# Graph edge-message layer with node MLP, residual add and layer normalisation

A Trainium2 kernel in raw Bass, and a series of changes to it. Each change is traced through the code, then its result is given.

The kernel walks 104 groups of 512 destination-sorted edges in 26 steps of four groups. For each group the Pool queue gathers source rows, the tensor engine transposes them and forms edge pre-activations from a 96-node window, and a one-hot matmul sums messages into PSUM, which the vector engine adds into `macc` and `dacc`. After each step `close_slab` hands 120 finished columns to `mslab` and shifts the accumulators. The node layers of the previous slab then run between the groups, `normalize` writes `y_sb`, and the sync queue stores it. Each engine has its own program, semaphore counts order them, and a general path runs if `flag` finds an edge outside its window.

## The reference

~~~python
import numpy as np
import jax
import jax.numpy as jnp
def _softmax(x, axis=-1):
    return jax.nn.softmax(x, axis=axis)
def _gelu(x):
    return jax.nn.gelu(x, approximate=True)
def _silu(x):
    return jax.nn.silu(x)
def _sigmoid(x):
    return jax.nn.sigmoid(x)
def _layernorm(x, axis=-1, eps=1e-05):
    m = jnp.mean(x, axis=axis, keepdims=True)
    v = jnp.var(x, axis=axis, keepdims=True)
    return (x - m) / jnp.sqrt(v + eps)
def _scatter_add(tgt, idx, src, axis=0):
    return tgt.at[idx].add(src)
def _segment_sum(src, seg, n):
    return jax.ops.segment_sum(src, seg, n)
kernel_name = 'mk_gnn_resnorm_d1_gnn_r32_450faa'
def setup_inputs(seed: int=0):
    np.random.seed(seed)
    _w = jnp.asarray
    def _rec_inputs():
        import jax
        import jax.numpy as jnp
        _gk = jax.random.key(seed)
        x = -0.000202 + 1 * jax.random.normal(jax.random.fold_in(_gk, 1), (3125, 128), jnp.float32)
        _s = jax.random.randint(jax.random.fold_in(_gk, 2), (25000,), 0, 3125, jnp.int32)
        _d = jax.random.randint(jax.random.fold_in(_gk, 3), (25000,), 0, 3125, jnp.int32)
        _loop = jnp.arange(3125, dtype=jnp.int32)
        src = jnp.concatenate([_s, _d, _loop])
        dst = jnp.concatenate([_d, _s, _loop])
        _o = jnp.argsort(dst, stable=True)
        src = src[_o]
        dst = dst[_o]
        edge_attr_32 = -5.3897e-05 + 0.999841 * jax.random.normal(jax.random.fold_in(_gk, 12), (53125, 32), jnp.float32)
        return (x, src, dst, edge_attr_32)
    x, src, dst, edge_attr_32 = _rec_inputs()
    def _L0_gnn_setup():
        import jax, jax.numpy as jnp
        import numpy as np
        N = 50000
        E = 25000
        DN = 128
        DE = 32
        BN = 128
        H = 128
        DO = 128
        SLOPE = 0.2
        def _lrelu(x):
            return jax.nn.leaky_relu(x, SLOPE)
        key = jax.random.key(seed)
        ks = jax.random.split(key, 30)
        def w(k, i, o):
            return jax.random.normal(k, (i, o), jnp.float32) / np.float32(np.sqrt(i))
        def b(k, o):
            return jax.random.normal(k, (o,), jnp.float32) * 0.01
        node_feat = jax.random.normal(ks[0], (N, DN), jnp.float32)
        e_feat = jax.random.normal(ks[1], (E, DE), jnp.float32)
        src = jax.random.randint(ks[2], (E,), 0, N)
        dst = jax.random.randint(ks[3], (E,), 0, N)
        return {'node_feat': node_feat, 'e_feat': e_feat, 'src': src, 'dst': dst, 'We': w(ks[4], DE, BN), 'be': b(ks[5], BN), 'Ws': w(ks[6], DN, BN), 'bs': b(ks[7], BN), 'Wd': w(ks[8], DN, BN), 'bd': b(ks[9], BN), 'T1': w(ks[10], BN, BN), 'tb1': b(ks[11], BN), 'T2': w(ks[12], BN, BN), 'tb2': b(ks[13], BN), 'Wpd': w(ks[14], DN, H), 'bpd': b(ks[15], H), 'Wpe': w(ks[16], BN, H), 'bpe': b(ks[17], H), 'P1': w(ks[18], H, H), 'pb1': b(ks[19], H), 'P2': w(ks[20], H, H), 'pb2': b(ks[21], H), 'P3': w(ks[22], H, DO), 'pb3': b(ks[23], DO)}
    _L0_gnn_all = _L0_gnn_setup()
    _L0_gnn_in = {k: v for k, v in _L0_gnn_all.items() if k in ('We', 'be', 'Ws', 'bs', 'Wd', 'bd', 'T1', 'tb1', 'T2', 'tb2', 'Wpd', 'bpd', 'Wpe', 'bpe', 'P1', 'pb1', 'P2', 'pb2', 'P3', 'pb3')}
    del _L0_gnn_all
    return {'x': x, 'src': src, 'dst': dst, 'edge_attr_32': edge_attr_32, 'L0_gnn_We': _L0_gnn_in['We'], 'L0_gnn_be': _L0_gnn_in['be'], 'L0_gnn_Ws': _L0_gnn_in['Ws'], 'L0_gnn_bs': _L0_gnn_in['bs'], 'L0_gnn_Wd': _L0_gnn_in['Wd'], 'L0_gnn_bd': _L0_gnn_in['bd'], 'L0_gnn_T1': _L0_gnn_in['T1'], 'L0_gnn_tb1': _L0_gnn_in['tb1'], 'L0_gnn_T2': _L0_gnn_in['T2'], 'L0_gnn_tb2': _L0_gnn_in['tb2'], 'L0_gnn_Wpd': _L0_gnn_in['Wpd'], 'L0_gnn_bpd': _L0_gnn_in['bpd'], 'L0_gnn_Wpe': _L0_gnn_in['Wpe'], 'L0_gnn_bpe': _L0_gnn_in['bpe'], 'L0_gnn_P1': _L0_gnn_in['P1'], 'L0_gnn_pb1': _L0_gnn_in['pb1'], 'L0_gnn_P2': _L0_gnn_in['P2'], 'L0_gnn_pb2': _L0_gnn_in['pb2'], 'L0_gnn_P3': _L0_gnn_in['P3'], 'L0_gnn_pb3': _L0_gnn_in['pb3']}
def reference(x, src, dst, edge_attr_32, L0_gnn_We, L0_gnn_be, L0_gnn_Ws, L0_gnn_bs, L0_gnn_Wd, L0_gnn_bd, L0_gnn_T1, L0_gnn_tb1, L0_gnn_T2, L0_gnn_tb2, L0_gnn_Wpd, L0_gnn_bpd, L0_gnn_Wpe, L0_gnn_bpe, L0_gnn_P1, L0_gnn_pb1, L0_gnn_P2, L0_gnn_pb2, L0_gnn_P3, L0_gnn_pb3):
    import jax
    import jax.numpy as jnp
    def _L0_gnn_ref(node_feat, e_feat, src, dst, We, be, Ws, bs, Wd, bd, T1, tb1, T2, tb2, Wpd, bpd, Wpe, bpe, P1, pb1, P2, pb2, P3, pb3):
        import jax, jax.numpy as jnp
        import numpy as np
        N = 50000
        E = 25000
        DN = 128
        DE = 32
        BN = 128
        H = 128
        DO = 128
        SLOPE = 0.2
        def _lrelu(x):
            return jax.nn.leaky_relu(x, SLOPE)
        n = node_feat.shape[0]
        e_in = e_feat @ We + be + (node_feat[src] @ Ws + bs) + (node_feat[dst] @ Wd + bd)
        e_emb = _lrelu(e_in @ T1 + tb1) @ T2 + tb2
        message = jax.ops.segment_sum(e_emb, dst, num_segments=n)
        h = node_feat @ Wpd + bpd + (message @ Wpe + bpe)
        h = _lrelu(h) @ P1 + pb1
        h = _lrelu(h) @ P2 + pb2
        out = _lrelu(h) @ P3 + pb3
        return out
    x = _layernorm(x + _L0_gnn_ref(x, edge_attr_32, src, dst, L0_gnn_We, L0_gnn_be, L0_gnn_Ws, L0_gnn_bs, L0_gnn_Wd, L0_gnn_bd, L0_gnn_T1, L0_gnn_tb1, L0_gnn_T2, L0_gnn_tb2, L0_gnn_Wpd, L0_gnn_bpd, L0_gnn_Wpe, L0_gnn_bpe, L0_gnn_P1, L0_gnn_pb1, L0_gnn_P2, L0_gnn_pb2, L0_gnn_P3, L0_gnn_pb3), axis=-1)
    return x
_drawn_inputs = setup_inputs
def setup_inputs(seed=0):
    import zlib
    import numpy as np
    out = dict(_drawn_inputs(seed))
    spreads = {}
    factors = {'L0_gnn_be': 5.778,
     'L0_gnn_bs': 6.138,
     'L0_gnn_bd': 6.043,
     'L0_gnn_tb1': 7.046,
     'L0_gnn_tb2': 3.825,
     'L0_gnn_bpd': 64.0,
     'L0_gnn_bpe': 64.0,
     'L0_gnn_pb1': 54.045,
     'L0_gnn_pb2': 33.854,
     'L0_gnn_pb3': 23.27}
    for name, (base, spread) in spreads.items():
        noise = np.random.default_rng([zlib.crc32(name.encode()), seed]).standard_normal(out[name].shape)
        drawn = base * np.exp(spread * noise) if base else spread * noise
        out[name] = jnp.asarray(drawn.astype(out[name].dtype))
    for name, factor in factors.items():
        out[name] = (out[name] * factor).astype(out[name].dtype)
    return out
~~~

## The kernel

This version passes the check below.

~~~python
from contextlib import ExitStack
import concourse.bass as bass
from concourse import mybir
F32 = mybir.dt.float32
I32 = mybir.dt.int32
ALU = mybir.AluOpType
ACT = mybir.ActivationFunctionType
AX = mybir.AxisListType
P = 128
NODES, EDGES, EDIM = 3125, 53125, 32
TILES = 4
GROUPS = 4
GROUP = TILES * P
STEPS = -(-EDGES // (GROUPS * GROUP))
NG = STEPS * GROUPS
SHIFT = 30
WIN = 96
SLAB = GROUPS * SHIFT
SPAN = SLAB - SHIFT + WIN
LEFT = NG // 2 * SHIFT + WIN // 2 - (NG + 1) * GROUP * NODES // (2 * EDGES)
SLABS = STEPS + 1
COLS = SLABS * SLAB
SLOPE = 0.2
EPS = 1e-5
CHUNK = 512
NCH = -(-COLS // CHUNK)
assert NODES + LEFT < SHIFT * (NG - 1) + WIN and NODES + LEFT < COLS
W_NAMES = ["WsT", "WdT", "T1", "T2T", "Wpe", "Wpd", "P1", "P2", "P3"]
B_NAMES = ["be", "bs", "bd", "tb2", "bpd", "bpe", "pb1", "pb2"]
def gnn_resnorm(nc, x, xT, srcT, dstT, eT, weights, WeT, bcols, brows, out):
    with ExitStack() as ctx:
        def sb(name, shape, dt=F32):
            return ctx.enter_context(nc.sbuf_tensor(name, shape, dt))
        def psum(name, shape):
            return ctx.enter_context(nc.psum_tensor(name, shape, F32))
        def sem(name):
            return ctx.enter_context(nc.semaphore(name))
        w_sb = sb("w_sb", [P, len(W_NAMES), P])
        wet_sb = sb("wet_sb", [P, EDIM])
        bc_sb = sb("bc_sb", [P, len(B_NAMES)])
        br_sb = sb("br_sb", [1, 2, P])
        xwin = sb("xwin", [P, GROUPS, WIN])
        xslab = sb("xslab", [P, SLAB])
        dst_i = sb("dst_i", [P, NG * TILES], I32)
        dst_f = sb("dst_f", [P, NG * TILES])
        rel = sb("rel", [P, NG, TILES])
        base_f = sb("base_f", [P, NG, TILES])
        bad = sb("bad", [P, NG * TILES])
        badsum = sb("badsum", [P, 1])
        flag = sb("flag", [1, 1], I32)
        iota_f = sb("iota_f", [P, CHUNK])
        ident = sb("ident", [P, P])
        ones = sb("ones", [P, P])
        bsum = sb("bsum", [P, 2])
        hbias = sb("hbias", [P, 1])
        eps_sb = sb("eps_sb", [P, 1])
        w_src = sb("w_src", [P, P])
        w_dst = sb("w_dst", [P, P])
        w_msg = sb("w_msg", [P, P])
        c_rows = sb("c_rows", [P, P])
        deg_w = sb("deg_w", [1, P])
        idx = sb("idx", [P, 2, 2 * TILES], I32)
        xg = sb("xg", [P, GROUPS, TILES, P])
        xgt = sb("xgt", [P, 2, GROUP])
        oh = sb("oh", [P, GROUPS, TILES, WIN])
        ohsum = sb("ohsum", [P, GROUPS, WIN])
        lhs = sb("lhs", [P, GROUPS, GROUP])
        rhs = sb("rhs", [P, GROUPS, P])
        h_low = sb("h_low", [P, 2, GROUP])
        h_sb = sb("h_sb", [P, 2, GROUP])
        macc = sb("macc", [P, SPAN])
        dacc = sb("dacc", [1, SPAN])
        mslab = sb("mslab", [P, SLAB])
        dslab = sb("dslab", [1, SLAB])
        hid_in = sb("hid_in", [P, 3, SLAB])
        hid = sb("hid", [P, 3, SLAB])
        stats = sb("stats", [SLAB, 6])
        mv = sb("mv", [SLAB, 2])
        sd = sb("sd", [SLAB, 1])
        rstd = sb("rstd", [SLAB, 1])
        y_raw = sb("y_raw", [SLAB, P])
        y_sb = sb("y_sb", [SLAB, P])
        gidx = sb("gidx", [P, 2, TILES], I32)
        gdst = sb("gdst", [P, TILES])
        gpre = sb("gpre", [P, P])
        goh = sb("goh", [P, CHUNK])
        mfull = sb("mfull", [P, NCH * CHUNK])
        dfull = sb("dfull", [1, NCH * CHUNK])
        ps_x = psum("ps_x", [P, 2, GROUP])
        ps_oh = psum("ps_oh", [P, GROUP])
        ps_h = psum("ps_h", [P, 2, GROUP])
        ps_m = psum("ps_m", [P, 2, GROUP // 2])
        ps_w = psum("ps_w", [P, GROUP])
        ps_l = psum("ps_l", [P, GROUP])
        w_in, dst_in, b_in = sem("w_in"), sem("dst_in"), sem("b_in")
        xwin_in = [sem(f"xwin_in{g}") for g in range(GROUPS)]
        xslab_in = sem("xslab_in")
        iota_done = sem("iota_done")
        ident_zero, ident_done, ones_done = sem("ident_zero"), sem("ident_done"), sem("ones_done")
        bias_done = sem("bias_done")
        setup_mm, setup_copied = sem("setup_mm"), sem("setup_copied")
        rel_step, bad_done, flag_mm, flag_done = sem("rel_step"), sem("bad_done"), sem("flag_mm"), sem("flag_done")
        acc_clear = sem("acc_clear")
        idx_in = [sem(f"idx_in{h}") for h in range(2)]
        gathered = [sem(f"gathered{g}") for g in range(GROUPS)]
        e_in = [sem(f"e_in{g}") for g in range(GROUPS)]
        xg_turned, xg_copied = sem("xg_turned"), sem("xg_copied")
        oh_ready, ohsum_ready = sem("oh_ready"), sem("ohsum_ready")
        oh_turned, oh_copied = sem("oh_turned"), sem("oh_copied")
        win_mm, win_ready = sem("win_mm"), sem("win_ready")
        pre_done, h_scaled, h_ready = sem("pre_done"), sem("h_scaled"), sem("h_ready")
        seg_done, m_added = sem("seg_done"), sem("m_added")
        acc_moved, slab_ready = sem("acc_moved"), sem("slab_ready")
        layer_mm, layer_biased, layer_act = sem("layer_mm"), sem("layer_biased"), sem("layer_act")
        stats_done, var_done, sd_done, rstd_done = sem("stats_done"), sem("var_done"), sem("sd_done"), sem("rstd_done")
        y_ready, y_out = sem("y_ready"), sem("y_out")
        g_in, g_gath, g_turned, g_copied = sem("g_in"), sem("g_gath"), sem("g_turned"), sem("g_copied")
        g_pre, g_added, g_h = sem("g_pre"), sem("g_added"), sem("g_h")
        g_dst, g_oh, g_mm, g_acc = sem("g_dst"), sem("g_oh"), sem("g_mm"), sem("g_acc")
        g_clear = sem("g_clear")
        def W(name):
            return w_sb[:, W_NAMES.index(name), :]
        def B(name, n=1):
            k = B_NAMES.index(name)
            return bc_sb[:, k:k + n]
        def wait(eng, s, value):
            if not isinstance(value, int) or value > 0:
                eng.wait_ge(s, value)
        block = ctx.enter_context(nc.Block())
        @block.sync
        def _(sp):
            def load_idx(i, half):
                for g in (2 * half, 2 * half + 1):
                    wait(sp, gathered[g], 16 * TILES * i)
                c = (i * (GROUPS * TILES)) + half * 2 * TILES
                sp.dma_start(idx[:, half, :], srcT[:, bass.ds(c, 2 * TILES)]).then_inc(idx_in[half], 16)
            def load_xslab(s, col):
                wait(sp, layer_mm, s * 4)
                sp.dma_start(xslab[:, :], xT[:, bass.ds(col, SLAB)]).then_inc(xslab_in, 16)
            def load_group(i, g):
                n = i * GROUPS + g
                wait(sp, win_mm, n - GROUPS + 1)
                sp.dma_start(xwin[:, g, :], xT[:, bass.ds(i * SLAB + g * SHIFT, WIN)]).then_inc(xwin_in[g], 16)
                wait(sp, pre_done, n - GROUPS + 1)
                sp.dma_start(lhs[WIN:P, g, :], eT[n]).then_inc(e_in[g], 16)
            def store(s):
                sp.wait_ge(y_ready, s + 1)
                sp.dma_start(out[bass.ds(s * SLAB, SLAB), :], y_sb[:, :]).then_inc(y_out, 16)
            load_idx(0, 0)
            load_idx(0, 1)
            sp.dma_start(w_sb[:, :, :], weights).then_inc(w_in, 16)
            sp.dma_start(dst_i[:, :], dstT).then_inc(dst_in, 16)
            sp.dma_start(wet_sb[:, :], WeT).then_inc(b_in, 16)
            sp.dma_start(bc_sb[:, :], bcols).then_inc(b_in, 16)
            sp.dma_start(br_sb[:, :, :], brows).then_inc(b_in, 16)
            def step(i, first, last):
                if not first:
                    load_xslab(i - 1, (i - 1) * SLAB)
                for g in range(GROUPS):
                    load_group(i, g)
                    if g >= 2 and not last:
                        load_idx(i + 1, g - 2)
            step(0, True, False)
            with sp.Fori(1, STEPS - 1) as i:
                step(i, False, False)
                store(i - 1)
            step(STEPS - 1, False, True)
            for s in range(STEPS - 2, SLABS):
                if s >= STEPS - 1:
                    load_xslab(s, s * SLAB)
                store(s)
            sp.wait_ge(y_out, 16 * SLABS)
            sp.wait_ge(flag_done, 1)
            wrong = sp.value_load(flag[0:1, 0:1], min_val=0, max_val=EDGES)
            with sp.If(wrong > 0):
                with sp.Fori(0, NG) as n:
                    sp.wait_ge(g_mm, n * (TILES * NCH))
                    sp.wait_ge(g_dst, n)
                    sp.dma_start(gidx[:, 0, :], srcT[:, bass.ds(n * TILES, TILES)]).then_inc(g_in, 16)
                    sp.dma_start(gidx[:, 1, :], dstT[:, bass.ds(n * TILES, TILES)]).then_inc(g_in, 16)
                    sp.dma_start(lhs[WIN:P, 0, :], eT[n]).then_inc(g_in, 16)
                with sp.Fori(0, SLABS) as s:
                    load_xslab(s + SLABS, s * SLAB)
                    sp.wait_ge(y_ready, s + SLABS + 1)
                    sp.dma_start(out[bass.ds(s * SLAB, SLAB), :], y_sb[:, :]).then_inc(y_out, 16)
                sp.wait_ge(y_out, 32 * SLABS)
        @block.gpsimd
        def _(pool):
            bound, zero = pool.alloc_register("bound"), pool.alloc_register("nothing")
            pool.reg_mov(zero, 0)
            def gather(i, g):
                n = i * GROUPS + g
                wait(pool, xg_turned, n - GROUPS + 1)
                if g % 2 == 0:
                    pool.wait_ge(idx_in[g // 2], (i + 1) * 16)
                pool.reg_add(bound, zero, NODES - 1)
                for j in range(TILES):
                    col = (g % 2) * TILES + j
                    pool.indirect_dma_start(
                        out=xg[:, g, j, :], out_offset=None, in_=x[:, :],
                        in_offset=bass.IndirectOffsetOnAxis(ap=idx[:, g // 2, col:col + 1], axis=0),
                        bounds_check=bound, oob_is_err=True).then_inc(gathered[g], 16)
            pool.iota(iota_f[:, :], [[1, CHUNK]], base=0, channel_multiplier=0,
                      allow_small_or_imprecise_dtypes=True).then_inc(iota_done, 1)
            pool.iota(base_f[:, :, :], [[SHIFT, NG], [0, TILES]], base=0, channel_multiplier=0,
                      allow_small_or_imprecise_dtypes=True).then_inc(iota_done, 1)
            pool.memset(ident[:, :], 0.0).then_inc(ident_zero, 1)
            pool.wait_ge(ident_zero, 1)
            pool.affine_select(out=ident[:, :], in_=ident[:, :], compare_op=ALU.not_equal, fill=1.0,
                               base=0, pattern=[[-1, P]], channel_multiplier=1).then_inc(ident_done, 1)
            for g in range(GROUPS):
                gather(0, g)
            with pool.Fori(1, STEPS) as i:
                for g in range(GROUPS):
                    gather(i, g)
            pool.wait_ge(flag_done, 1)
            wrong = pool.value_load(flag[0:1, 0:1], min_val=0, max_val=EDGES)
            with pool.If(wrong > 0):
                with pool.Fori(0, NG) as n:
                    pool.wait_ge(g_in, (n + 1) * 48)
                    pool.wait_ge(g_turned, n * TILES)
                    pool.reg_add(bound, zero, NODES - 1)
                    for side in range(2):
                        for j in range(TILES):
                            pool.indirect_dma_start(
                                out=xg[:, side, j, :], out_offset=None, in_=x[:, :],
                                in_offset=bass.IndirectOffsetOnAxis(ap=gidx[:, side, j:j + 1], axis=0),
                                bounds_check=bound, oob_is_err=True).then_inc(g_gath, 16)
        @block.tensor
        def _(pe):
            pe.wait_ge(w_in, 16)
            pe.wait_ge(b_in, 48)
            pe.wait_ge(bias_done, 1)
            pe.wait_ge(ones_done, 1)
            pe.matmul(ps_x[:, 0, 0:P], W("WsT"), W("T1"), start=True, stop=True).then_inc(setup_mm, 1)
            pe.matmul(ps_x[:, 0, P:2 * P], W("WdT"), W("T1"), start=True, stop=True).then_inc(setup_mm, 1)
            pe.matmul(ps_x[:, 0, 2 * P:3 * P], W("T2T"), W("Wpe"), start=True, stop=True).then_inc(setup_mm, 1)
            pe.matmul(ps_x[:, 1, 0:P], bsum[:, 1:2].to_broadcast([P, P]), W("T1"), start=True, stop=False)
            pe.matmul(ps_x[:, 1, 0:P], ones[0:1, :], br_sb[0:1, 0, :], start=False, stop=True).then_inc(setup_mm, 1)
            pe.matmul(ps_x[0:1, 1, P:2 * P], B("tb2"), W("Wpe"), start=True, stop=True).then_inc(setup_mm, 1)
            pe.matmul(ps_h[WIN:P, 0, 0:P], wet_sb[:, :], W("T1"), start=True, stop=True).then_inc(setup_mm, 1)
            pe.wait_ge(bad_done, 1)
            pe.matmul(ps_m[0:1, 0, 0:1], badsum[:, :], ones[:, 0:1], start=True, stop=True).then_inc(flag_mm, 1)
            pe.wait_ge(flag_done, 1)
            pe.wait_ge(setup_copied, 9)
            pe.wait_ge(ident_done, 1)
            def window(i, g):
                n = i * GROUPS + g
                wait(pe, win_ready, n)
                pe.wait_ge(xwin_in[g], (i + 1) * 16)
                pe.matmul(ps_w[0:WIN, 0:P], xwin[:, g, :], w_dst[:, :],
                          start=True, stop=True).then_inc(win_mm, 1)
            def turn(i, g):
                n = i * GROUPS + g
                pe.wait_ge(oh_ready, n + 1)
                wait(pe, oh_copied, n)
                for j in range(TILES):
                    mm = pe.transpose(ps_oh[0:WIN, j * P:(j + 1) * P], oh[:, g, j, :], ident[:, :])
                mm.then_inc(oh_turned, 1)
                pe.wait_ge(gathered[g], (i + 1) * (16 * TILES))
                wait(pe, xg_copied, n - 1)
                for j in range(TILES):
                    mm = pe.transpose(ps_x[:, g % 2, j * P:(j + 1) * P], xg[:, g, j, :], ident[:, :])
                mm.then_inc(xg_turned, 1)
            def pre(i, g):
                n = i * GROUPS + g
                pe.wait_ge(xg_copied, n + 1)
                pe.wait_ge(oh_copied, n + 1)
                pe.wait_ge(win_ready, n + 1)
                pe.wait_ge(e_in[g], (i + 1) * 16)
                wait(pe, h_ready, n - 1)
                for j in range(TILES):
                    c = slice(j * P, (j + 1) * P)
                    pe.matmul(ps_h[:, g % 2, c], xgt[:, g % 2, c], w_src[:, :], start=True, stop=False)
                    mm = pe.matmul(ps_h[:, g % 2, c], lhs[:, g, c], rhs[:, g, :], start=False, stop=True)
                mm.then_inc(pre_done, 1)
            def seg(i, g):
                n = i * GROUPS + g
                pe.wait_ge(h_ready, n + 1)
                pe.wait_ge(ohsum_ready, n + 1)
                wait(pe, m_added, n)
                for j in range(TILES):
                    pe.matmul(ps_m[:, 0, 0:WIN], h_sb[:, g % 2, j * P:(j + 1) * P], oh[:, g, j, :],
                              start=(j == 0), stop=(j == TILES - 1))
                pe.matmul(ps_m[0:1, 1, 0:WIN], ones[:, 0:1], ohsum[:, g, :],
                          start=True, stop=True).then_inc(seg_done, 1)
            def layer(s, k):
                o = ps_l[:, 0:SLAB]
                if k == 0:
                    wait(pe, y_ready, s)
                    pe.wait_ge(slab_ready, s + 1)
                    pe.wait_ge(xslab_in, s * 16 + 16)
                    pe.matmul(o, W("Wpd"), xslab[:, :], start=True, stop=False)
                    pe.matmul(o, w_msg[:, :], mslab[:, :], start=False, stop=False)
                    pe.matmul(o, deg_w[0:1, :], dslab[0:1, :], start=False, stop=True).then_inc(layer_mm, 1)
                elif k < 3:
                    pe.wait_ge(layer_act, s * 3 + k)
                    pe.matmul(o, W(f"P{k}"), hid[:, k - 1, :], start=True, stop=True).then_inc(layer_mm, 1)
                else:
                    pe.wait_ge(layer_act, s * 3 + 3)
                    o = ps_l[0:SLAB, 0:P]
                    pe.matmul(o, hid[:, 2, :], W("P3"), start=True, stop=False)
                    pe.matmul(o, ones[0:1, 0:SLAB], br_sb[0:1, 1, :], start=False, stop=False)
                    pe.matmul(o, xslab[:, :], ident[:, :], start=False, stop=True).then_inc(layer_mm, 1)
            def step(i, first):
                for g in range(GROUPS):
                    window(i, g)
                    turn(i, g)
                    if g >= 2 and not first:
                        layer(i - 1, 2 * (g - 2))
                    if g >= 1:
                        pre(i, g - 1)
                    elif not first:
                        pre(i - 1, GROUPS - 1)
                    if g >= 2 and not first:
                        layer(i - 1, 2 * (g - 2) + 1)
                    if g >= 2:
                        seg(i, g - 2)
                    elif not first:
                        seg(i - 1, g + GROUPS - 2)
            step(0, True)
            with pe.Fori(1, STEPS) as i:
                step(i, False)
            pre(STEPS - 1, GROUPS - 1)
            seg(STEPS - 1, GROUPS - 2)
            seg(STEPS - 1, GROUPS - 1)
            for s in range(STEPS - 1, SLABS):
                for k in range(4):
                    layer(s, k)
            wrong = pe.value_load(flag[0:1, 0:1], min_val=0, max_val=EDGES)
            with pe.If(wrong > 0):
                with pe.Fori(0, NG) as n:
                    pe.wait_ge(g_gath, (n + 1) * (32 * TILES))
                    pe.wait_ge(g_in, (n + 1) * 48)
                    for j in range(TILES):
                        m = n * TILES + j
                        pe.wait_ge(g_copied, m)
                        pe.transpose(ps_x[:, 0, 0:P], xg[:, 0, j, :], ident[:, :])
                        pe.transpose(ps_x[:, 0, P:2 * P], xg[:, 1, j, :], ident[:, :]).then_inc(g_turned, 1)
                        pe.wait_ge(g_copied, m + 1)
                        pe.matmul(ps_h[:, 0, 0:P], xgt[:, 0, 0:P], w_src[:, :], start=True, stop=False)
                        pe.matmul(ps_h[:, 0, 0:P], xgt[:, 0, P:2 * P], w_dst[:, :], start=False, stop=False)
                        pe.matmul(ps_h[:, 0, 0:P], lhs[WIN:P, 0, j * P:(j + 1) * P], rhs[WIN:P, 0, :],
                                  start=False, stop=True).then_inc(g_pre, 1)
                        pe.wait_ge(g_h, m + 1)
                        for c in range(NCH):
                            k = m * NCH + c
                            pe.wait_ge(g_oh, k + 1)
                            pe.wait_ge(g_acc, k)
                            pe.matmul(ps_x[:, 1, :], h_sb[:, 0, 0:P], goh[:, :], start=True, stop=True)
                            pe.matmul(ps_h[0:1, 1, :], ones[:, 0:1], goh[:, :], start=True,
                                      stop=True).then_inc(g_mm, 1)
                with pe.Fori(0, SLABS) as s:
                    for k in range(4):
                        layer(s + SLABS, k)
        @block.scalar
        def _(act):
            def copy_x(i, g):
                n = i * GROUPS + g
                act.wait_ge(xg_turned, n + 1)
                wait(act, pre_done, n - 1)
                act.activation(xgt[:, g % 2, :], ps_x[:, g % 2, :], ACT.Copy).then_inc(xg_copied, 1)
            def scale(i, g):
                n = i * GROUPS + g
                act.wait_ge(pre_done, n + 1)
                wait(act, h_ready, n - 1)
                act.activation(h_low[:, g % 2, :], ps_h[:, g % 2, :], ACT.Copy, scale=SLOPE).then_inc(h_scaled, 1)
            def layer_out(s, k):
                act.wait_ge(layer_mm, s * 4 + (k + 1))
                b = [hbias[:, :], B("pb1"), B("pb2")][k]
                act.activation(hid_in[:, k, :], ps_l[:, 0:SLAB], ACT.Identity,
                               bias=b).then_inc(layer_biased, 1)
            def deviation(s):
                act.wait_ge(var_done, s + 1)
                act.activation(sd[:, :], mv[:, 1:2], ACT.Sqrt, bias=eps_sb[0:SLAB, :]).then_inc(sd_done, 1)
            def step(i, first):
                for g in range(GROUPS):
                    copy_x(i, g)
                    if g >= 2 and not first:
                        layer_out(i - 1, 2 * (g - 2))
                    if g >= 1:
                        scale(i, g - 1)
                    elif not first:
                        scale(i - 1, GROUPS - 1)
                    if g == 2 and not first:
                        layer_out(i - 1, 1)
                if not first:
                    deviation(i - 1)
            act.wait_ge(bias_done, 3)
            step(0, True)
            with act.Fori(1, STEPS) as i:
                step(i, False)
            scale(STEPS - 1, GROUPS - 1)
            for s in range(STEPS - 1, SLABS):
                for k in range(3):
                    layer_out(s, k)
                deviation(s)
            act.wait_ge(flag_done, 1)
            wrong = act.value_load(flag[0:1, 0:1], min_val=0, max_val=EDGES)
            with act.If(wrong > 0):
                with act.Fori(0, NG * TILES) as m:
                    act.wait_ge(g_turned, m + 1)
                    act.activation(xgt[:, 0, 0:2 * P], ps_x[:, 0, 0:2 * P], ACT.Copy).then_inc(g_copied, 1)
                with act.Fori(0, SLABS) as s:
                    for k in range(3):
                        layer_out(s + SLABS, k)
                    deviation(s + SLABS)
        @block.vector
        def _(dve):
            dve.memset(ones[:, :], 1.0).then_inc(ones_done, 1)
            dve.memset(eps_sb[:, :], EPS)
            dve.memset(macc[:, :], 0.0).then_inc(acc_clear, 1)
            dve.memset(dacc[:, :], 0.0).then_inc(acc_clear, 1)
            dve.wait_ge(b_in, 48)
            dve.tensor_tensor(bsum[:, 0:1], B("be"), B("bs"), ALU.add).then_inc(setup_copied, 1)
            dve.wait_ge(setup_copied, 1)
            dve.tensor_tensor(bsum[:, 1:2], bsum[:, 0:1], B("bd"), ALU.add).then_inc(bias_done, 1)
            dve.tensor_tensor(hbias[:, :], B("bpd"), B("bpe"), ALU.add).then_inc(bias_done, 2)
            dve.wait_ge(dst_in, 16)
            dve.tensor_scalar(dst_f[:, :], dst_i[:, :], float(LEFT), None, ALU.add).then_inc(rel_step, 1)
            dve.wait_ge(rel_step, 1)
            dve.wait_ge(iota_done, 2)
            relv = rel[:, :, :].rearrange("p n j -> p (n j)")
            dve.tensor_tensor(relv, dst_f[:, :], base_f[:, :, :].rearrange("p n j -> p (n j)"),
                              ALU.subtract).then_inc(rel_step, 1)
            dve.wait_ge(rel_step, 2)
            dve.tensor_scalar(bad[:, :], relv, 0.0, None, ALU.is_lt).then_inc(rel_step, 1)
            dve.wait_ge(rel_step, 3)
            dve.scalar_tensor_tensor(out=bad[:, :], in0=relv, scalar=float(WIN - 1), in1=bad[:, :],
                                     op0=ALU.is_gt, op1=ALU.add).then_inc(rel_step, 1)
            dve.wait_ge(rel_step, 4)
            dve.tensor_reduce(badsum[:, :], bad[:, :], AX.X, ALU.add).then_inc(bad_done, 1)
            dve.wait_ge(setup_mm, 6)
            dve.tensor_copy(w_src[:, :], ps_x[:, 0, 0:P]).then_inc(setup_copied, 1)
            dve.tensor_copy(w_dst[:, :], ps_x[:, 0, P:2 * P]).then_inc(setup_copied, 1)
            dve.tensor_copy(w_msg[:, :], ps_x[:, 0, 2 * P:3 * P]).then_inc(setup_copied, 1)
            dve.tensor_copy(c_rows[:, :], ps_x[:, 1, 0:P]).then_inc(setup_copied, 1)
            dve.tensor_copy(deg_w[0:1, :], ps_x[0:1, 1, P:2 * P]).then_inc(setup_copied, 1)
            for g in range(GROUPS):
                cp = dve.tensor_copy(rhs[WIN:P, g, :], ps_h[WIN:P, 0, 0:P])
                if g < 3:
                    cp.then_inc(setup_copied, 1)
                else:
                    cp.then_inc(acc_clear, 1)
            dve.wait_ge(flag_mm, 1)
            dve.tensor_copy(flag[:, :], ps_m[0:1, 0, 0:1]).then_inc(flag_done, 1)
            dve.wait_ge(acc_clear, 3)
            dve.wait_ge(setup_copied, 9)
            def one_hot(i, g):
                n = i * GROUPS + g
                wait(dve, seg_done, n - GROUPS + 1)
                dve.tensor_tensor(
                    oh[:, g, :, :], iota_f[:, None, 0:WIN].to_broadcast([P, TILES, WIN]),
                    rel[:, bass.ds(n, 1), :].rearrange("p a j -> p (a j)")[:, :, None].to_broadcast([P, TILES, WIN]),
                    ALU.is_equal).then_inc(oh_ready, 1)
                dve.wait_ge(oh_ready, n + 1)
                dve.tensor_reduce(ohsum[:, g, :], oh[:, g, :, :].rearrange("p j w -> p w j"), AX.X,
                                  ALU.add).then_inc(ohsum_ready, 1)
            def operands(i, g):
                n = i * GROUPS + g
                dve.wait_ge(win_mm, n + 1)
                wait(dve, pre_done, n - GROUPS + 1)
                dve.tensor_tensor(rhs[0:WIN, g, :], ps_w[0:WIN, 0:P], c_rows[0:WIN, :],
                                  ALU.add).then_inc(win_ready, 1)
                dve.wait_ge(oh_turned, n + 1)
                dve.tensor_copy(lhs[0:WIN, g, :], ps_oh[0:WIN, :]).then_inc(oh_copied, 1)
            def hidden(i, g):
                n = i * GROUPS + g
                dve.wait_ge(h_scaled, n + 1)
                wait(dve, seg_done, n - 1)
                dve.tensor_tensor(h_sb[:, g % 2, :], ps_h[:, g % 2, :], h_low[:, g % 2, :], ALU.max).then_inc(h_ready, 1)
            def layer_out(s, k):
                dve.wait_ge(layer_biased, s * 3 + (k + 1))
                dve.scalar_tensor_tensor(out=hid[:, k, :], in0=hid_in[:, k, :], scalar=SLOPE, in1=hid_in[:, k, :],
                                         op0=ALU.mult, op1=ALU.max).then_inc(layer_act, 1)
            def add_sums(i, g, moves):
                n = i * GROUPS + g
                dve.wait_ge(seg_done, n + 1)
                wait(dve, acc_moved, moves * 2)
                wait(dve, m_added, n)
                o = g * SHIFT
                dve.tensor_tensor(macc[:, o:o + WIN], macc[:, o:o + WIN], ps_m[:, 0, 0:WIN], ALU.add)
                dve.tensor_tensor(dacc[:, o:o + WIN], dacc[:, o:o + WIN], ps_m[0:1, 1, 0:WIN],
                                  ALU.add).then_inc(m_added, 1)
            def close_slab(s):
                dve.wait_ge(m_added, (s + 1) * GROUPS)
                wait(dve, layer_mm, s * 4)
                dve.tensor_copy(mslab[:, :], macc[:, 0:SLAB])
                dve.tensor_copy(dslab[:, :], dacc[:, 0:SLAB]).then_inc(slab_ready, 1)
                dve.wait_ge(slab_ready, s + 1)
                dve.tensor_copy(macc[:, 0:SPAN - SLAB], macc[:, SLAB:SPAN])
                dve.tensor_copy(dacc[:, 0:SPAN - SLAB], dacc[:, SLAB:SPAN]).then_inc(acc_moved, 1)
                dve.wait_ge(acc_moved, s * 2 + 1)
                dve.memset(macc[:, SPAN - SLAB:SPAN], 0.0)
                dve.memset(dacc[:, SPAN - SLAB:SPAN], 0.0).then_inc(acc_moved, 1)
            def normalize(s):
                y = ps_l[0:SLAB, 0:P]
                dve.wait_ge(layer_mm, s * 4 + 4)
                dve.bn_stats(stats[:, :], y).then_inc(stats_done, 1)
                dve.wait_ge(stats_done, s + 1)
                dve.tensor_copy(y_raw[:, :], y)
                dve.bn_aggr(mv[:, :], stats[:, :]).then_inc(var_done, 1)
                dve.wait_ge(sd_done, s + 1)
                dve.reciprocal(rstd[:, :], sd[:, :]).then_inc(rstd_done, 1)
                dve.wait_ge(rstd_done, s + 1)
                wait(dve, y_out, s * 16)
                dve.tensor_scalar(y_sb[:, :], y_raw[:, :], mv[:, 0:1], rstd[:, 0:1], ALU.subtract,
                                  ALU.mult).then_inc(y_ready, 1)
            def step(i, first):
                for g in range(GROUPS):
                    one_hot(i, g)
                    operands(i, g)
                    if g >= 2 and not first:
                        layer_out(i - 1, 2 * (g - 2))
                    if g >= 1:
                        hidden(i, g - 1)
                    elif not first:
                        hidden(i - 1, GROUPS - 1)
                    if g == 2 and not first:
                        layer_out(i - 1, 1)
                    if g >= 2:
                        add_sums(i, g - 2, i)
                    elif not first:
                        add_sums(i - 1, g + GROUPS - 2, i - 1)
                    if g == 1 and not first:
                        close_slab(i - 1)
                if not first:
                    normalize(i - 1)
            step(0, True)
            with dve.Fori(1, STEPS) as i:
                step(i, False)
            hidden(STEPS - 1, GROUPS - 1)
            for g in (GROUPS - 2, GROUPS - 1):
                add_sums(STEPS - 1, g, STEPS - 1)
            close_slab(STEPS - 1)
            for k in range(3):
                layer_out(STEPS - 1, k)
            normalize(STEPS - 1)
            dve.wait_ge(acc_moved, 2 * STEPS)
            dve.wait_ge(layer_mm, 4 * (STEPS - 1) + 1)
            dve.tensor_copy(mslab[:, :], macc[:, 0:SLAB])
            dve.tensor_copy(dslab[:, :], dacc[:, 0:SLAB]).then_inc(slab_ready, 1)
            for k in range(3):
                layer_out(STEPS, k)
            normalize(STEPS)
            wrong = dve.value_load(flag[0:1, 0:1], min_val=0, max_val=EDGES)
            with dve.If(wrong > 0):
                dve.memset(mfull[:, :], 0.0).then_inc(g_clear, 1)
                dve.memset(dfull[:, :], 0.0).then_inc(g_clear, 1)
                dve.wait_ge(g_clear, 2)
                with dve.Fori(0, NG) as n:
                    dve.wait_ge(g_mm, n * (TILES * NCH))
                    dve.tensor_copy(gdst[:, :], dst_f[:, bass.ds(n * TILES, TILES)]).then_inc(g_dst, 1)
                    dve.wait_ge(g_dst, n + 1)
                    for j in range(TILES):
                        m = n * TILES + j
                        dve.wait_ge(g_pre, m + 1)
                        dve.tensor_tensor(gpre[:, :], ps_h[:, 0, 0:P], c_rows[:, :], ALU.add).then_inc(g_added, 1)
                        dve.wait_ge(g_added, m + 1)
                        dve.wait_ge(g_mm, m * NCH)
                        dve.scalar_tensor_tensor(out=h_sb[:, 0, 0:P], in0=gpre[:, :], scalar=SLOPE, in1=gpre[:, :],
                                                 op0=ALU.mult, op1=ALU.max).then_inc(g_h, 1)
                        for c in range(NCH):
                            k = m * NCH + c
                            dve.wait_ge(g_mm, k)
                            dve.tensor_scalar(goh[:, :], iota_f[:, :], float(CHUNK * c), gdst[:, j:j + 1],
                                              ALU.add, ALU.is_equal).then_inc(g_oh, 1)
                            dve.wait_ge(g_mm, k + 1)
                            dve.wait_ge(g_acc, k)
                            s = slice(c * CHUNK, (c + 1) * CHUNK)
                            dve.tensor_tensor(mfull[:, s], mfull[:, s], ps_x[:, 1, :], ALU.add)
                            dve.tensor_tensor(dfull[:, s], dfull[:, s], ps_h[0:1, 1, :], ALU.add).then_inc(g_acc, 1)
                dve.wait_ge(g_acc, NG * TILES * NCH)
                with dve.Fori(0, SLABS) as s:
                    dve.wait_ge(layer_mm, (s + SLABS) * 4)
                    dve.tensor_copy(mslab[:, :], mfull[:, bass.ds(s * SLAB, SLAB)])
                    dve.tensor_copy(dslab[:, :], dfull[:, bass.ds(s * SLAB, SLAB)]).then_inc(slab_ready, 1)
                    for k in range(3):
                        layer_out(s + SLABS, k)
                    normalize(s + SLABS)
def kernel(**inputs):
    import numpy as np
    import concourse.bacc as bacc
    from concourse.bass_utils import run_bass_kernel_spmd as run
    a = {k.replace("L0_gnn_", ""): np.ascontiguousarray(v) for k, v in inputs.items()}
    padded = NG * GROUP
    def edges(v, fill):
        full = np.full((padded,) + v.shape[1:], fill, v.dtype)
        full[:EDGES] = v
        return full.reshape((NG, P, TILES) + v.shape[1:])
    xT = np.zeros((P, COLS), a["x"].dtype)
    xT[:, LEFT:LEFT + NODES] = a["x"].T
    a["WsT"], a["WdT"], a["T2T"] = a["Ws"].T, a["Wd"].T, a["T2"].T
    arrays = {
        "x": a["x"],
        "xT": xT,
        "srcT": edges(a["src"], 0).transpose(1, 0, 2).reshape(P, -1),
        "dstT": edges(a["dst"], NODES).transpose(1, 0, 2).reshape(P, -1),
        "eT": edges(a["edge_attr_32"], 0).transpose(0, 3, 2, 1).reshape(NG, EDIM, GROUP),
        "weights": np.stack([a[k] for k in W_NAMES], axis=1),
        "WeT": a["We"].T,
        "bcols": np.stack([a[k] for k in B_NAMES], axis=1),
        "brows": np.stack([a["tb1"], a["pb3"]])[None],
    }
    nc = bacc.Bacc("TRN2", target_bir_lowering=False, num_devices=1)
    feed, args = {}, []
    for name, v in arrays.items():
        feed[f"in_{name}"] = np.ascontiguousarray(v)
        args.append(nc.dram_tensor(f"in_{name}", v.shape, mybir.dt.from_np(v.dtype), kind="ExternalInput").ap())
    args.append(nc.dram_tensor("out_rows", (COLS, P), F32, kind="ExternalOutput").ap())
    gnn_resnorm(nc, *args)
    r = run(nc, [feed], core_ids=[0])
    return r.results[0]["out_rows"][LEFT:LEFT + NODES]
~~~

## The check

Each version is built for the chip and then run in the instruction-level simulator with its race detector on. The run must end, and the outputs must be finite and agree with the reference within bounds. A version can fail by a data race (a PSUM bank conflict among them), a semaphore race, a deadlock, NaN or inf, wrong values, a read of memory that it has not written, or a refusal by the build. The simulator fills memory that was never written with NaN and refuses most reads of bytes that still belong to an earlier tile.

## Change 1, to the kernel above

~~~diff
--- before.py
+++ after.py
@@ -319,7 +319,8 @@
                     elif not first:
                         seg(i - 1, g + GROUPS - 2)
             step(0, True)
-            with pe.Fori(1, STEPS) as i:
+            step(1, False)
+            with pe.Fori(2, STEPS) as i:
                 step(i, False)
             pre(STEPS - 1, GROUPS - 1)
             seg(STEPS - 1, GROUPS - 2)
@@ -329,12 +330,12 @@
                     layer(s, k)
             wrong = pe.value_load(flag[0:1, 0:1], min_val=0, max_val=EDGES)
             with pe.If(wrong > 0):
-                with pe.Fori(0, NG) as n:
+                def general_group(n):
                     pe.wait_ge(g_gath, (n + 1) * (32 * TILES))
                     pe.wait_ge(g_in, (n + 1) * 48)
                     for j in range(TILES):
                         m = n * TILES + j
-                        pe.wait_ge(g_copied, m)
+                        wait(pe, g_copied, m)
                         pe.transpose(ps_x[:, 0, 0:P], xg[:, 0, j, :], ident[:, :])
                         pe.transpose(ps_x[:, 0, P:2 * P], xg[:, 1, j, :], ident[:, :]).then_inc(g_turned, 1)
                         pe.wait_ge(g_copied, m + 1)
@@ -373,9 +374,11 @@
             def deviation(s):
                 act.wait_ge(var_done, s + 1)
                 act.activation(sd[:, :], mv[:, 1:2], ACT.Sqrt, bias=eps_sb[0:SLAB, :]).then_inc(sd_done, 1)
-            def step(i, first):
+            def step(i, first, second):
                 for g in range(GROUPS):
                     copy_x(i, g)
+                    if g == 1 and not first and not second:
+                        store(i - 2)
                     if g >= 2 and not first:
                         layer_out(i - 1, 2 * (g - 2))
                     if g >= 1:
@@ -386,25 +389,37 @@
                         layer_out(i - 1, 1)
                 if not first:
                     deviation(i - 1)
+            def store(s, before=0):
+                act.wait_ge(y_ready, s + (before + 1))
+                act.dma_start(out[bass.ds(s * SLAB, SLAB), :], y_sb[:, :]).then_inc(y_out, 16)
             act.wait_ge(bias_done, 3)
-            step(0, True)
-            with act.Fori(1, STEPS) as i:
-                step(i, False)
+            step(0, True, False)
+            step(1, False, True)
+            with act.Fori(2, STEPS) as i:
+                step(i, False, False)
             scale(STEPS - 1, GROUPS - 1)
+            store(STEPS - 2)
             for s in range(STEPS - 1, SLABS):
                 for k in range(3):
                     layer_out(s, k)
                 deviation(s)
+                store(s)
+            act.wait_ge(y_out, 16 * SLABS)
             act.wait_ge(flag_done, 1)
             wrong = act.value_load(flag[0:1, 0:1], min_val=0, max_val=EDGES)
             with act.If(wrong > 0):
-                with act.Fori(0, NG * TILES) as m:
+                def general_tile(m):
                     act.wait_ge(g_turned, m + 1)
                     act.activation(xgt[:, 0, 0:2 * P], ps_x[:, 0, 0:2 * P], ACT.Copy).then_inc(g_copied, 1)
+                general_tile(0)
+                with act.Fori(1, NG * TILES) as m:
+                    general_tile(m)
                 with act.Fori(0, SLABS) as s:
                     for k in range(3):
                         layer_out(s + SLABS, k)
                     deviation(s + SLABS)
+                    store(s, SLABS)
+                act.wait_ge(y_out, 32 * SLABS)
         @block.vector
         def _(dve):
             dve.memset(ones[:, :], 1.0).then_inc(ones_done, 1)
@@ -527,7 +542,8 @@
                 if not first:
                     normalize(i - 1)
             step(0, True)
-            with dve.Fori(1, STEPS) as i:
+            step(1, False)
+            with dve.Fori(2, STEPS) as i:
                 step(i, False)
             hidden(STEPS - 1, GROUPS - 1)
             for g in (GROUPS - 2, GROUPS - 1):
@@ -548,8 +564,8 @@
                 dve.memset(mfull[:, :], 0.0).then_inc(g_clear, 1)
                 dve.memset(dfull[:, :], 0.0).then_inc(g_clear, 1)
                 dve.wait_ge(g_clear, 2)
-                with dve.Fori(0, NG) as n:
-                    dve.wait_ge(g_mm, n * (TILES * NCH))
+                def general_group(n):
+                    wait(dve, g_mm, n * (TILES * NCH))
                     dve.tensor_copy(gdst[:, :], dst_f[:, bass.ds(n * TILES, TILES)]).then_inc(g_dst, 1)
                     dve.wait_ge(g_dst, n + 1)
                     for j in range(TILES):
@@ -557,7 +573,7 @@
                         dve.wait_ge(g_pre, m + 1)
                         dve.tensor_tensor(gpre[:, :], ps_h[:, 0, 0:P], c_rows[:, :], ALU.add).then_inc(g_added, 1)
                         dve.wait_ge(g_added, m + 1)
-                        dve.wait_ge(g_mm, m * NCH)
+                        wait(dve, g_mm, m * NCH)
                         dve.scalar_tensor_tensor(out=h_sb[:, 0, 0:P], in0=gpre[:, :], scalar=SLOPE, in1=gpre[:, :],
                                                  op0=ALU.mult, op1=ALU.max).then_inc(g_h, 1)
                         for c in range(NCH):
~~~

The change adds output stores on the scalar queue beside the sync block's `store`, unrolls a second step on three engines, and puts the tensor and vector fallback bodies into `general_group`. Two things are to be checked: whether `normalize`'s wait on `y_out` covers every DMA that reads `y_sb`, and whether a taken fallback still issues every `g_turned`, `g_pre` and `g_mm` increment awaited elsewhere.

The sync block's `store` waits for `y_ready` at `s + 1`, copies `y_sb` to `out` and adds 16 to `y_out`. The scalar block's new `store` does the same for the same slab, so each slab has two DMAs reading `y_sb`, worth 32. `normalize(1)` still runs `wait(dve, y_out, s * 16)`, which is 16, before it rewrites `y_sb`. Both slab-0 stores are released by `y_ready` at 1, and neither waits for the other to finish. Either store alone can supply the 16. The Trainium skill's DMA page adds that two DMAs in flight on one semaphore can fill a count between them. The wait does not cover both reads.

On the tensor and vector engines `general_group` is only defined; no line calls it. A taken fallback issues no `g_turned`, `g_pre` or `g_mm`, so `general_tile(0)` waits forever on `g_turned`. That branch stands after the main pass, while the ambiguous `y_out` wait is met in step 2 of 26. The semaphore race comes first.

Verdict: it fails with a semaphore race.

Result: the version failed with a semaphore race.

~~~text
SemaphoreRace: DVE (I-1521) waits for semaphore $153 y_out >= 16, which can be met by SP (I-173) (incremented it to 16) and also by Activation (I-1067) (incremented it to 32): on hardware the wait may pass after either.
~~~

## Change 2, to the kernel above

~~~diff
--- before.py
+++ after.py
@@ -373,9 +373,11 @@
             def deviation(s):
                 act.wait_ge(var_done, s + 1)
                 act.activation(sd[:, :], mv[:, 1:2], ACT.Sqrt, bias=eps_sb[0:SLAB, :]).then_inc(sd_done, 1)
-            def step(i, first):
+            def step(i, first, second):
                 for g in range(GROUPS):
                     copy_x(i, g)
+                    if g == 1 and not first and not second:
+                        store(i - 2)
                     if g >= 2 and not first:
                         layer_out(i - 1, 2 * (g - 2))
                     if g >= 1:
@@ -386,15 +388,22 @@
                         layer_out(i - 1, 1)
                 if not first:
                     deviation(i - 1)
+            def store(s, before=0):
+                act.wait_ge(y_ready, s + (before + 1))
+                act.dma_start(out[bass.ds(s * SLAB, SLAB), :], y_sb[:, :]).then_inc(y_out, 16)
             act.wait_ge(bias_done, 3)
-            step(0, True)
-            with act.Fori(1, STEPS) as i:
-                step(i, False)
+            step(0, True, False)
+            step(1, False, True)
+            with act.Fori(2, STEPS) as i:
+                step(i, False, False)
             scale(STEPS - 1, GROUPS - 1)
+            store(STEPS - 2)
             for s in range(STEPS - 1, SLABS):
                 for k in range(3):
                     layer_out(s, k)
                 deviation(s)
+                store(s)
+            act.wait_ge(y_out, 16 * SLABS)
             act.wait_ge(flag_done, 1)
             wrong = act.value_load(flag[0:1, 0:1], min_val=0, max_val=EDGES)
             with act.If(wrong > 0):
~~~

The change gives the scalar block its own `store`, which writes `y_sb` to `out` during the main pass, and unrolls that block's second step, leaving the sync block as it was. Two things are to be checked: whether the `y_ready` count awaited by `store(i - 2)` is reachable without later scalar work, and whether `normalize`'s wait on `y_out` covers every DMA that reads `y_sb`.

`store(i - 2)` stands in scalar step i and waits for `y_ready` at i - 1, which `normalize(i - 2)` gives at the end of vector step i - 1. Up to that point the vector engine needs the scalar engine's copies and scalings of step i - 1, `layer_out(i - 2, k)` for three k, and `deviation(i - 2)`. All of these stand in scalar step i - 1 or earlier, so the count is reached without later scalar work.

The sync block still issues its own `store(s)`. Slab 0 is therefore read from `y_sb` by two DMAs, both released by `y_ready` at 1, each adding 16 to `y_out`. They write the same rows of `out` with the same bytes as long as `y_sb` stays unchanged. `normalize(1)` guards `y_sb` with `wait(dve, y_out, s * 16)`, a threshold of 16 against 32 increments. Its earlier wait on `sd_done` shows that the scalar store was issued, not that it finished. Sixteen can come from the sync store or from the scalar store, and the scalar store can still be reading when `y_sb` is overwritten. That is a semaphore race on `y_out`.

Verdict: it fails with a semaphore race.

Result: the version failed with a semaphore race.

~~~text
SemaphoreRace: DVE (I-1496) waits for semaphore $153 y_out >= 16, which can be met by SP (I-173) (incremented it to 16) and also by Activation (I-1143) (incremented it to 32): on hardware the wait may pass after either.
~~~

## Change 3, to the kernel above

~~~diff
--- before.py
+++ after.py
@@ -476,7 +476,7 @@
             def add_sums(i, g, moves):
                 n = i * GROUPS + g
                 dve.wait_ge(seg_done, n + 1)
-                wait(dve, acc_moved, moves * 2)
+                wait(dve, acc_moved, moves)
                 wait(dve, m_added, n)
                 o = g * SHIFT
                 dve.tensor_tensor(macc[:, o:o + WIN], macc[:, o:o + WIN], ps_m[:, 0, 0:WIN], ALU.add)
@@ -487,10 +487,8 @@
                 wait(dve, layer_mm, s * 4)
                 dve.tensor_copy(mslab[:, :], macc[:, 0:SLAB])
                 dve.tensor_copy(dslab[:, :], dacc[:, 0:SLAB]).then_inc(slab_ready, 1)
-                dve.wait_ge(slab_ready, s + 1)
                 dve.tensor_copy(macc[:, 0:SPAN - SLAB], macc[:, SLAB:SPAN])
-                dve.tensor_copy(dacc[:, 0:SPAN - SLAB], dacc[:, SLAB:SPAN]).then_inc(acc_moved, 1)
-                dve.wait_ge(acc_moved, s * 2 + 1)
+                dve.tensor_copy(dacc[:, 0:SPAN - SLAB], dacc[:, SLAB:SPAN])
                 dve.memset(macc[:, SPAN - SLAB:SPAN], 0.0)
                 dve.memset(dacc[:, SPAN - SLAB:SPAN], 0.0).then_inc(acc_moved, 1)
             def normalize(s):
@@ -536,7 +534,7 @@
             for k in range(3):
                 layer_out(STEPS - 1, k)
             normalize(STEPS - 1)
-            dve.wait_ge(acc_moved, 2 * STEPS)
+            dve.wait_ge(acc_moved, STEPS)
             dve.wait_ge(layer_mm, 4 * (STEPS - 1) + 1)
             dve.tensor_copy(mslab[:, :], macc[:, 0:SLAB])
             dve.tensor_copy(dslab[:, :], dacc[:, 0:SLAB]).then_inc(slab_ready, 1)
~~~

The change drops two waits inside `close_slab`, has it increment `acc_moved` once per slab, and lowers the `acc_moved` thresholds in `add_sums` and before the last slab. Two things are to be checked: whether the copies and memsets on `macc` and `dacc` remain ordered where their ranges overlap, and whether each new `acc_moved` threshold is reached exactly when the matching slab's move and clearing are complete.

In `close_slab`, `mslab` is copied from `macc` columns 0 to 119. The shift then writes columns 0 to 65 from columns 120 to 185, and the memset writes columns 66 to 185. The `dslab` copy still increments `slab_ready`, but no line now waits for it here. The last wait covering vector work is `m_added`, which ends at the preceding `add_sums`. All these operands start at partition 0, so the held rule on the Trainium skill's VectorE page does not keep the shift back until earlier vector instructions finish. Its write of columns 0 to 65 is unordered against the `mslab` copy's read of them. The memset over the shift's source and the matching `dacc` pairs are further hazards, later in program order.

`acc_moved` now rises once per slab, on the `dacc` memset that ends `close_slab`. `add_sums(i, 0, i)` follows i closings and waits for i; the final wait for 26 follows 26 closings. These thresholds fit, but they stand behind the data race on `macc` in slab 0.

Verdict: it fails with a data race.

Result: the version failed with a data race.

~~~text
RaceCondition: Single-core race (core 0)
WRITE(macc) without proper synchronization with prior op READ(macc) which is DVE instruction #60, but this WRITE is only synchronized with DVE instructions through #59.
Prior Instruction I-1358 : DVE TensorCopy wait:S[layer_mm]>=R[DVE_tmp_1311] out=[dt.float32@mslab_set:[[120, 128], [1, 120]]] in=[dt.float32@macc_set:[[186, 128], [1, 120]]] 
Current Instruction I-1360 : DVE TensorCopy out=[dt.float32@macc_set:[[186, 128], [1, 66]]] in=[dt.float32@macc_set+120:[[186, 128], [1, 66]]] 
~~~

## Change 4, to the kernel above

~~~diff
--- before.py
+++ after.py
@@ -87,11 +87,10 @@
         mfull = sb("mfull", [P, NCH * CHUNK])
         dfull = sb("dfull", [1, NCH * CHUNK])
         ps_x = psum("ps_x", [P, 2, GROUP])
-        ps_oh = psum("ps_oh", [P, GROUP])
+        ps_oh = psum("ps_oh", [P, 2, GROUP])
         ps_h = psum("ps_h", [P, 2, GROUP])
-        ps_m = psum("ps_m", [P, 2, GROUP // 2])
-        ps_w = psum("ps_w", [P, GROUP])
-        ps_l = psum("ps_l", [P, GROUP])
+        ps_m = psum("ps_m", [P, 4, P])
+        ps_s = psum("ps_s", [P, 4, P])
         w_in, dst_in, b_in = sem("w_in"), sem("dst_in"), sem("b_in")
         xwin_in = [sem(f"xwin_in{g}") for g in range(GROUPS)]
         xslab_in = sem("xslab_in")
@@ -246,16 +245,16 @@
             pe.wait_ge(ident_done, 1)
             def window(i, g):
                 n = i * GROUPS + g
-                wait(pe, win_ready, n)
+                wait(pe, win_ready, n - 1)
                 pe.wait_ge(xwin_in[g], (i + 1) * 16)
-                pe.matmul(ps_w[0:WIN, 0:P], xwin[:, g, :], w_dst[:, :],
+                pe.matmul(ps_s[0:WIN, g % 2, :], xwin[:, g, :], w_dst[:, :],
                           start=True, stop=True).then_inc(win_mm, 1)
             def turn(i, g):
                 n = i * GROUPS + g
                 pe.wait_ge(oh_ready, n + 1)
-                wait(pe, oh_copied, n)
+                wait(pe, oh_copied, n - 1)
                 for j in range(TILES):
-                    mm = pe.transpose(ps_oh[0:WIN, j * P:(j + 1) * P], oh[:, g, j, :], ident[:, :])
+                    mm = pe.transpose(ps_oh[0:WIN, g % 2, j * P:(j + 1) * P], oh[:, g, j, :], ident[:, :])
                 mm.then_inc(oh_turned, 1)
                 pe.wait_ge(gathered[g], (i + 1) * (16 * TILES))
                 wait(pe, xg_copied, n - 1)
@@ -278,16 +277,15 @@
                 n = i * GROUPS + g
                 pe.wait_ge(h_ready, n + 1)
                 pe.wait_ge(ohsum_ready, n + 1)
-                wait(pe, m_added, n)
+                wait(pe, m_added, n - 1)
                 for j in range(TILES):
-                    pe.matmul(ps_m[:, 0, 0:WIN], h_sb[:, g % 2, j * P:(j + 1) * P], oh[:, g, j, :],
+                    pe.matmul(ps_m[:, g % 2, 0:WIN], h_sb[:, g % 2, j * P:(j + 1) * P], oh[:, g, j, :],
                               start=(j == 0), stop=(j == TILES - 1))
-                pe.matmul(ps_m[0:1, 1, 0:WIN], ones[:, 0:1], ohsum[:, g, :],
+                pe.matmul(ps_m[0:1, 2 + g % 2, 0:WIN], ones[:, 0:1], ohsum[:, g, :],
                           start=True, stop=True).then_inc(seg_done, 1)
             def layer(s, k):
-                o = ps_l[:, 0:SLAB]
+                o = ps_s[:, 2 + k % 2, 0:SLAB]
                 if k == 0:
-                    wait(pe, y_ready, s)
                     pe.wait_ge(slab_ready, s + 1)
                     pe.wait_ge(xslab_in, s * 16 + 16)
                     pe.matmul(o, W("Wpd"), xslab[:, :], start=True, stop=False)
@@ -295,10 +293,12 @@
                     pe.matmul(o, deg_w[0:1, :], dslab[0:1, :], start=False, stop=True).then_inc(layer_mm, 1)
                 elif k < 3:
                     pe.wait_ge(layer_act, s * 3 + k)
+                    if k == 1:
+                        wait(pe, y_ready, s)
                     pe.matmul(o, W(f"P{k}"), hid[:, k - 1, :], start=True, stop=True).then_inc(layer_mm, 1)
                 else:
                     pe.wait_ge(layer_act, s * 3 + 3)
-                    o = ps_l[0:SLAB, 0:P]
+                    o = ps_s[0:SLAB, 3, :]
                     pe.matmul(o, hid[:, 2, :], W("P3"), start=True, stop=False)
                     pe.matmul(o, ones[0:1, 0:SLAB], br_sb[0:1, 1, :], start=False, stop=False)
                     pe.matmul(o, xslab[:, :], ident[:, :], start=False, stop=True).then_inc(layer_mm, 1)
@@ -368,7 +368,7 @@
             def layer_out(s, k):
                 act.wait_ge(layer_mm, s * 4 + (k + 1))
                 b = [hbias[:, :], B("pb1"), B("pb2")][k]
-                act.activation(hid_in[:, k, :], ps_l[:, 0:SLAB], ACT.Identity,
+                act.activation(hid_in[:, k, :], ps_s[:, 2 + k % 2, 0:SLAB], ACT.Identity,
                                bias=b).then_inc(layer_biased, 1)
             def deviation(s):
                 act.wait_ge(var_done, s + 1)
@@ -460,10 +460,10 @@
                 n = i * GROUPS + g
                 dve.wait_ge(win_mm, n + 1)
                 wait(dve, pre_done, n - GROUPS + 1)
-                dve.tensor_tensor(rhs[0:WIN, g, :], ps_w[0:WIN, 0:P], c_rows[0:WIN, :],
+                dve.tensor_tensor(rhs[0:WIN, g, :], ps_s[0:WIN, g % 2, :], c_rows[0:WIN, :],
                                   ALU.add).then_inc(win_ready, 1)
                 dve.wait_ge(oh_turned, n + 1)
-                dve.tensor_copy(lhs[0:WIN, g, :], ps_oh[0:WIN, :]).then_inc(oh_copied, 1)
+                dve.tensor_copy(lhs[0:WIN, g, :], ps_oh[0:WIN, g % 2, :]).then_inc(oh_copied, 1)
             def hidden(i, g):
                 n = i * GROUPS + g
                 dve.wait_ge(h_scaled, n + 1)
@@ -494,7 +494,7 @@
                 dve.memset(macc[:, SPAN - SLAB:SPAN], 0.0)
                 dve.memset(dacc[:, SPAN - SLAB:SPAN], 0.0).then_inc(acc_moved, 1)
             def normalize(s):
-                y = ps_l[0:SLAB, 0:P]
+                y = ps_s[0:SLAB, 3, :]
                 dve.wait_ge(layer_mm, s * 4 + 4)
                 dve.bn_stats(stats[:, :], y).then_inc(stats_done, 1)
                 dve.wait_ge(stats_done, s + 1)
@@ -536,7 +536,7 @@
             for k in range(3):
                 layer_out(STEPS - 1, k)
             normalize(STEPS - 1)
-            dve.wait_ge(acc_moved, 2 * STEPS)
+            dve.wait_ge(acc_moved, STEPS)
             dve.wait_ge(layer_mm, 4 * (STEPS - 1) + 1)
             dve.tensor_copy(mslab[:, :], macc[:, 0:SLAB])
             dve.tensor_copy(dslab[:, :], dacc[:, 0:SLAB]).then_inc(slab_ready, 1)
~~~

The change double-buffers `ps_oh` and the `ps_m` sums by group parity, merges `ps_w` and `ps_l` into `ps_s`, and relaxes several waits to match. Two things are to be checked: whether the window and layer slots of `ps_s` are never rewritten before their readers finish, and whether `add_sums` reads the `ps_m` slots that `seg` wrote for the same group.

`ps_s` holds 4 × 128 fp32 values per partition, 2,048 bytes, which is one PSUM bank. By bytes its slots are safe: `window` n reuses slot `g % 2` only after `win_ready` reaches n - 1, and the layer slots alternate behind `layer_act` and `y_ready`. For n = 1, however, `wait(pe, win_ready, n - 1)` has value 0 and emits nothing. `window(0, 1)` then writes slot 1 behind its own wait for `xwin_in[1]` and the waits of `turn(0, 0)` for `oh_ready` and `gathered[0]`, none of which follows `operands(0, 0)`, which reads slot 0 once `win_mm` is 1. Both use partitions 0 to 95 of the same bank, unordered. The Trainium skill's PSUM page calls two engines on one bank and quadrant a collision even with disjoint columns.

`seg` now writes `ps_m` slots `g % 2` and `2 + g % 2`, but `add_sums` still reads slots 0 and 1, so its sums are wrong. The wait for `STEPS` is also below the final count, because `close_slab` still adds two to `acc_moved`, but `normalize(STEPS - 1)` has already waited for vector work behind the last closing. The wrong sums stand later: `add_sums(0, 0, 0)` follows two further `operands` calls, so the `ps_s` conflict is met first.

Verdict: it fails with a data race.

Result: the version failed with a data race.

~~~text
PsumBankConflict: PSUM bank conflict (core 0): DVE READ(ps_s) and the earlier PE WRITE(ps_s) both use PSUM bank 7, partitions 0-31, and nothing orders them: the earlier instruction is PE instruction #18 and engine DVE is only synchronized with PE instructions through #9. Two engines may not access one 2048-byte PSUM bank within the same 32-partition quadrant at the same time, reads included and whether or not their bytes overlap (here partitions 0-95 on PE and 0-95 on DVE): the bank is one single-ported RAM per partition and the hardware does not arbitrate. On trn2 the NEFF runs to completion and NRT reports TRAINIUM_NC_ERROR_TYPE_PSUM_COLLISION (NRT_EXEC_COMPLETED_WITH_ERR, code 1004), a colliding read can return corrupted data and a colliding Activation or DVE write is mostly dropped; measured for every pairing of a PE write, an Activation read or write and a DVE read or write in one block, clean across quadrants and across banks. Order the two with a semaphore wait, or put them on different banks. (neuron-cc's scheduler fences such pairs, in a pass concourse does not run; Tile serializes the accesses to each PSUM bank.)
[cut]
~~~
